# Linear-attention layer with layer norms, conditional modulation and a residual

A Trainium2 kernel in raw Bass, and a series of changes to it. Each change is traced through the code, then its result is given.

The rows are taken in `G` groups of 512, each of `T` = 4 tiles of 128 rows, and every engine runs its own stream through `steps`, whose `body(i, ...)` prepares group `i + 1` (N), projects group `i` (F), does attention for group `i - 1` (B) and the output for group `i - 2` (O). Tensor forms transposes, projections and attention products in eight PSUM banks, of which `bv_[0]` and `bv_[1]` serve the query/value tiles and also the output product. Scalar does exponentials, tanh and copies, vector does maxima, subtractions, statistics and the residual, Pool does the normalisation constants, and sync moves `x` in and results out. `x_all` holds every group, most other working buffers are single or two-deep by parity of `i`, and counting semaphores such as `qv_d`, `v_d`, `qsub_d`, `o_d` and `res_d` order writers and readers. The first and last steps are unrolled with integer counts, and the steps between run in a hardware loop, where the counts are register expressions.

## The inputs

The reference program's inputs, by name, type and shape:

~~~text
x: float32 [128, 64, 256]
cond_2048: float32 [128, 512]
mask_BxSx1_fk1: float32 [128, 64, 1]
L0_cond_ln_w: float32 [256]
L0_cond_ln_b: float32 [256]
L0_cond_Wq: float32 [256, 256]
L0_cond_bq: float32 [256]
L0_cond_Wk: float32 [256, 256]
L0_cond_bk: float32 [256]
L0_cond_Wv: float32 [256, 256]
L0_cond_bv: float32 [256]
L0_cond_W_emb: float32 [512, 512]
L0_cond_b_emb: float32 [512]
L0_cond_ln2_w: float32 [256]
L0_cond_ln2_b: float32 [256]
L0_cond_W_out: float32 [256, 256]
L0_cond_b_out: float32 [256]
~~~

## The kernel

This version passes the check below.

~~~python
import numpy as np
import concourse.bass as bass
from concourse import mybir
from contextlib import ExitStack
def build_layer(nc, x, cond_t, mask_cols, mask_rows, ln_w, ln_b, wq, bq, wk, bk, wv, bv, w_emb, b_emb,
                ln2_w, ln2_b, w_out, b_out, out):
    fp32 = mybir.dt.float32
    f32r = mybir.dt.float32r
    ALU = mybir.AluOpType
    ACT = mybir.ActivationFunctionType
    AX = mybir.AxisListType
    P = 128
    ROWS, D = x.shape
    BATCH, SEQ = mask_rows.shape
    HEADS = 8
    DH = D // HEADS
    C = D // P
    HC = HEADS // C
    GT = 512
    G = ROWS // GT
    T = GT // P
    GB = GT // SEQ
    E = cond_t.shape[0]
    EC = E // P
    AW = DH + 1
    EPS = 1e-5
    ctx = ExitStack()
    with ctx:
        def sb(name, shape, dt=fp32):
            return ctx.enter_context(nc.sbuf_tensor(name, shape, dt))
        def sem(name):
            return ctx.enter_context(nc.semaphore(name))
        x_all = sb("x_all", [P, G, T * D])
        w_k = sb("w_k", [P, C, D])
        w_qv_hi = sb("w_qv_hi", [P, C, 2 * D], f32r)
        w_qv_lo = sb("w_qv_lo", [P, C, 2 * D], f32r)
        w_k_hi = sb("w_k_hi", [P, C, D], f32r)
        w_k_lo = sb("w_k_lo", [P, C, D], f32r)
        w_o = sb("w_o", [P, C, D])
        bo_all = sb("bo_all", [P, D])
        ident = sb("ident", [P, P])
        mod_scale = sb("mod_scale", [P, C, BATCH])
        mod_shift = sb("mod_shift", [P, C, BATCH])
        mask_c = sb("mask_c", [P, ROWS // P])
        n_row = sb("n_row", [2, ROWS], f32r)
        ones2 = sb("ones2", [2, P], f32r)
        neg_half = sb("neg_half", [P, T])
        emb = sb("emb", [P, 2 * C, BATCH])
        lnw = sb("lnw", [P, C])
        lnb = sb("lnb", [P, C])
        ln2w = sb("ln2w", [P, C])
        ln2b = sb("ln2b", [P, C])
        b_e = sb("b_e", [P, 2 * C])
        brow = sb("brow", [1, 3 * D])
        fold = sb("fold", [P, C, P])
        inv_row = sb("inv_row", [1, P])
        mask_r = sb("mask_r", [P, SEQ])
        n_hi = sb("n_hi", [P, SEQ], f32r)
        n_lo = sb("n_lo", [P, SEQ], f32r)
        xstat = sb("xstat", [P, T, 6])
        xmv = sb("xmv", [P, T, 2])
        xr = sb("xr", [P, 4, T])
        xhat = sb("xhat", [P, 2, T, D])
        xt_hi = sb("xt_hi", [P, C, GT], f32r)
        xt_lo = sb("xt_lo", [P, C, GT], f32r)
        kmax = sb("kmax", [P, C, GB])
        k_t = sb("k_t", [P, 2, C, GT])
        qmax = sb("qmax", [P, T, HEADS])
        q_s = sb("q_s", [P, 2, T, D])
        v_s = sb("v_s", [P, 2, T, HEADS, AW])
        e_k = sb("e_k", [P, T, D])
        kv = sb("kv", [P, GB, C, HC * AW])
        rk = sb("rk", [P, 2, GB // 2, C])
        q_t = sb("q_t", [P, C, GT])
        rq = sb("rq", [P, T, HEADS])
        y_s = sb("y_s", [P, T, D])
        ystat = sb("ystat", [P, T, 6])
        ymv = sb("ymv", [P, T, 2])
        yr = sb("yr", [P, 4, T])
        z_s = sb("z_s", [P, C, GT])
        th = sb("th", [P, C, GT])
        h_s = sb("h_s", [P, 2, C, GT])
        w_qv = q_t
        w_e = h_s[:, :, :, :].rearrange("p a c n -> p (a c) n")
        cond = th[:, 0, :].rearrange("p (c b) -> p c b", c=EC)
        tanh_c = th[:, 1, :].rearrange("p (c b) -> p c b", c=EC)
        def bank(name):
            return ctx.enter_context(nc.psum_tensor(name, [P, 512], fp32))
        bt = [bank("bt0"), bank("bt1")]
        be = [bank("be0"), bank("be1")]
        bk_ = [bank("bk0"), bank("bk1")]
        bv_ = [bank("bv0"), bank("bv1")]
        w_in = sem("w_in")
        m_in = sem("m_in")
        c_in = sem("c_in")
        n_rows_in = sem("n_rows_in")
        x_in = [sem("x_in0"), sem("x_in1")]
        stored = sem("stored")
        pool_init = sem("pool_init")
        id_zero = sem("id_zero")
        fold_ready = sem("fold_ready")
        beta_done = sem("beta_done")
        tanh_c_ready = sem("tanh_c_ready")
        silu_c_ready = sem("silu_c_ready")
        emb_done = sem("emb_done")
        n_ready = sem("n_ready")
        setup_v = sem("setup_v")
        weights_ready = sem("weights_ready")
        mod_ready = sem("mod_ready")
        xstat_d = sem("xstat_d")
        xmv_d = sem("xmv_d")
        xr_d = sem("xr_d")
        xhat_d = sem("xhat_d")
        xt_d = sem("xt_d")
        hi_d = sem("hi_d")
        lo_d = sem("lo_d")
        k_d = sem("k_d")
        kmax_d = sem("kmax_d")
        ksub_d = sem("ksub_d")
        kexp_d = sem("kexp_d")
        qv_d = sem("qv_d")
        v_d = sem("v_d")
        qmax_d = sem("qmax_d")
        qsub_d = sem("qsub_d")
        qexp_d = sem("qexp_d")
        ekt_d = sem("ekt_d")
        ek_d = sem("ek_d")
        att_d = sem("att_d")
        rk_d = sem("rk_d")
        kv_d = sem("kv_d")
        eqt_d = sem("eqt_d")
        qt_d = sem("qt_d")
        y_d = sem("y_d")
        rq_d = sem("rq_d")
        ys_d = sem("ys_d")
        ystat_d = sem("ystat_d")
        ymv_d = sem("ymv_d")
        yr_d = sem("yr_d")
        yhat_d = sem("yhat_d")
        yt_d = sem("yt_d")
        zs_d = sem("zs_d")
        z_d = sem("z_d")
        th_d = sem("th_d")
        h_d = sem("h_d")
        xb_d = sem("xb_d")
        o_d = sem("o_d")
        res_d = sem("res_d")
        block = ctx.enter_context(nc.Block())
        def wait(eng, s, n):
            if isinstance(n, int) and n <= 0:
                return
            eng.wait_ge(s, n)
        def wait_apart(eng, s, n):
            wait(eng, s, n)
            if not isinstance(n, int):
                eng.nop(nofuse=True)
        def steps(eng, body):
            def at(i):
                body(i, i % 2, i + 1 < G, 0 <= i < G, 0 <= i - 1 < G, 0 <= i - 2 < G)
            for i in (-1, 0, 1, 2):
                at(i)
            with eng.Fori(1, G // 2 - 1) as turn:
                body(2 * turn + 1, 1, True, True, True, True)
                body(2 * turn + 2, 0, True, True, True, True)
            for i in range(G - 1, G + 2):
                at(i)
        x_h = x.rearrange("(g t p) d -> g p t d", t=T, p=P)
        o_h = out.rearrange("(g t p) d -> g p t d", t=T, p=P)
        def group_of(tensor, g):
            return tensor[:, g:g + 1, :] if isinstance(g, int) else tensor[:, bass.ds(g, 1), :]
        def span(g, n):
            return slice(g * n, g * n + n) if isinstance(g, int) else bass.ds(g * n, n)
        @block.sync
        def _(sp):
            def load_x(g, parity):
                sp.dma_start(group_of(x_all, g).rearrange("p g (t d) -> p (g t) d", t=T),
                             x_h[span(g, 1)].rearrange("g p t d -> p (g t) d")).then_inc(x_in[parity], 16)
            load_x(0, 0)
            sp.dma_start(w_qv[:, :, 0:D], wq.rearrange("(c p) n -> p c n", p=P)).then_inc(w_in, 16)
            sp.dma_start(w_qv[:, :, D:2 * D], wv.rearrange("(c p) n -> p c n", p=P)).then_inc(w_in, 16)
            sp.dma_start(w_k[:, :, :], wk.rearrange("(c p) n -> p c n", p=P)).then_inc(w_in, 16)
            load_x(1, 1)
            sp.dma_start(w_o[:, :, :], w_out.rearrange("(c p) n -> p c n", p=P)).then_inc(w_in, 16)
            sp.dma_start(bo_all[:, :], b_out[None, :].broadcast_to([P, D])).then_inc(w_in, 16)
            def store(g):
                wait(sp, res_d, 2 * g + 2)
                sp.dma_start(o_h[span(g, 1)].rearrange("g p t d -> p (g t) d"),
                             group_of(x_all, g).rearrange("p g (t d) -> p (g t) d", t=T)).then_inc(stored, 16)
            def body(i, par, N, F, B, O):
                if N and not (isinstance(i, int) and i < 1):
                    wait(sp, xstat_d, 4 * i)
                    load_x(i + 1, 1 - par)
                if O and not (isinstance(i, int) and i < 3):
                    store(i - 3)
            steps(sp, body)
            store(G - 1)
            sp.wait_ge(stored, 16 * G)
        @block.gpsimd
        def _(pool):
            for dst, src in ((lnw, ln_w), (lnb, ln_b), (ln2w, ln2_w), (ln2b, ln2_b), (b_e, b_emb)):
                pool.dma_start(dst[:, :], src).then_inc(m_in, 16)
            pool.dma_start(brow[:, 0:D], bq[None, :]).then_inc(m_in, 16)
            pool.dma_start(brow[:, D:2 * D], bv[None, :]).then_inc(m_in, 16)
            pool.dma_start(brow[:, 2 * D:3 * D], bk[None, :]).then_inc(m_in, 16)
            pool.dma_start(mask_c[:, :], mask_cols).then_inc(m_in, 16)
            pool.dma_start(mask_r[:, :], mask_rows).then_inc(m_in, 16)
            pool.memset(ident[:, :], 0.0).then_inc(id_zero, 1)
            pool.memset(neg_half[:, :], -0.5).then_inc(pool_init, 1)
            pool.wait_ge(id_zero, 1)
            pool.affine_select(out=ident[:, :], in_=ident[:, :], compare_op=ALU.not_equal, fill=1.0, base=0,
                               pattern=[[-1, P]], channel_multiplier=1).then_inc(pool_init, 1)
            pool.memset(inv_row[:, :], 1.0 / D).then_inc(pool_init, 1)
            pool.memset(ones2[:, :].bitcast(fp32), 1.0).then_inc(pool_init, 1)
            pool.memset(v_s[:, :, :, :, DH:AW], 1.0).then_inc(pool_init, 1)
            pool.memset(kv[:, :, :, :], 0.0).then_inc(pool_init, 1)
            def body(i, par, N, F, B, O):
                if O:
                    g = i - 2
                    if isinstance(g, int) and g == 0:
                        pool.wait_ge(mod_ready, C)
                    for c in range(C):
                        wait(pool, zs_d, 2 * g + c + 1)
                        nc.gpsimd.tensor_tensor(
                            z_s[:, c, :].rearrange("p (b s) -> p b s", s=SEQ),
                            z_s[:, c, :].rearrange("p (b s) -> p b s", s=SEQ),
                            mod_shift[:, c, span(g, GB)].unsqueeze(2).broadcast_to([P, GB, SEQ]),
                            ALU.add).then_inc(z_d, 1)
                if N:
                    g = i + 1
                    if isinstance(g, int) and g == 0:
                        pool.wait_ge(pool_init, 1)
                    wait(pool, xhat_d, 4 * g)
                    wait_apart(pool, xmv_d, 4 * g + 4)
                    nc.gpsimd.tensor_scalar(xr[:, 0, :], xmv[:, :, 1], 1.0, EPS, ALU.mult, ALU.add).then_inc(xr_d, 1)
                    wait(pool, xr_d, 4 * g + 1)
                    nc.gpsimd.tensor_tensor(xr[:, 1, :], xr[:, 0, :], neg_half[:, :], ALU.pow).then_inc(xr_d, 1)
                    wait(pool, xr_d, 4 * g + 2)
                    nc.gpsimd.tensor_tensor(xr[:, 2, :], xmv[:, :, 0], xr[:, 1, :], ALU.mult).then_inc(xr_d, 1)
                    wait_apart(pool, xr_d, 4 * g + 3)
                    nc.gpsimd.tensor_scalar(xr[:, 3, :], xr[:, 2, :], -1.0, 1.0, ALU.mult, ALU.add).then_inc(xr_d, 1)
                if F:
                    g = i
                    if isinstance(g, int) and g == 0:
                        pool.wait_ge(w_in, 80)
                    wait(pool, xhat_d, 4 * g + 4)
                    xg = group_of(x_all, g).rearrange("p g (t d) -> p (g t) d", t=T)
                    nc.gpsimd.tensor_tensor(xg, xg, bo_all[:, :].unsqueeze(1).broadcast_to([P, T, D]),
                                            ALU.add).then_inc(xb_d, 1)
                if B:
                    g = i - 1
                    wait(pool, yhat_d, 4 * g)
                    wait_apart(pool, ymv_d, 4 * g + 4)
                    nc.gpsimd.tensor_scalar(yr[:, 0, :], ymv[:, :, 1], 1.0, EPS, ALU.mult, ALU.add).then_inc(yr_d, 1)
                    wait(pool, yr_d, 4 * g + 1)
                    nc.gpsimd.tensor_tensor(yr[:, 1, :], yr[:, 0, :], neg_half[:, :], ALU.pow).then_inc(yr_d, 1)
                    wait(pool, yr_d, 4 * g + 2)
                    nc.gpsimd.tensor_tensor(yr[:, 2, :], ymv[:, :, 0], yr[:, 1, :], ALU.mult).then_inc(yr_d, 1)
                    wait_apart(pool, yr_d, 4 * g + 3)
                    nc.gpsimd.tensor_scalar(yr[:, 3, :], yr[:, 2, :], -1.0, 0.0, ALU.mult, ALU.add).then_inc(yr_d, 1)
                    wait_apart(pool, yr_d, 4 * g + 4)
                    for t in range(T):
                        nc.gpsimd.tensor_scalar(y_s[:, t, :], y_s[:, t, :], yr[:, 1, t:t + 1], yr[:, 3, t:t + 1],
                                                ALU.mult, ALU.add).then_inc(yhat_d, 1)
            steps(pool, body)
        @block.scalar
        def _(act):
            act.dma_start(cond[:, :, :], cond_t.rearrange("(c p) b -> p c b", p=P)).then_inc(c_in, 16)
            act.dma_start(w_e[:, :, :], w_emb.rearrange("(c p) n -> p c n", p=P)).then_inc(c_in, 16)
            act.wait_ge(c_in, 32)
            nc.scalar.activation(tanh_c[:, :, :], cond[:, :, :], ACT.Tanh, scale=0.5).then_inc(tanh_c_ready, 1)
            act.wait_ge(n_ready, 2)
            act.dma_start(n_row[0:1, :].bitcast(fp32).rearrange("o (b s) -> o b s", s=SEQ),
                          n_hi[:, :].bitcast(fp32)).then_inc(n_rows_in, 16)
            act.dma_start(n_row[1:2, :].bitcast(fp32).rearrange("o (b s) -> o b s", s=SEQ),
                          n_lo[:, :].bitcast(fp32)).then_inc(n_rows_in, 16)
            def v_tile(i, par, t):
                wait(act, qv_d, 4 * i + t + 1)
                if t == 0:
                    wait(act, att_d, i - 1)
                nc.scalar.activation(v_s[:, par, t, :, 0:DH],
                                     bv_[t % 2][:, D:2 * D].rearrange("p (h d) -> p h d", d=DH), ACT.Copy,
                                     scale=mask_c[:, i * T + t:i * T + t + 1] if isinstance(i, int)
                                     else mask_c[:, bass.ds(i * T + t, 1)]).then_inc(v_d, 1)
            def kv_blocks(g, e):
                wait(act, rk_d, 2 * g + e + 1)
                if e == 0:
                    wait(act, y_d, 4 * g)
                for h in range(HC):
                    rows = slice(h * DH, h * DH + DH)
                    nc.scalar.activation(
                        kv[rows, e:GB:2, :, h * AW:h * AW + AW],
                        be[e][rows, 0:GB // 2 * C * AW].rearrange("p (b c n) -> p b c n", c=C, n=AW),
                        ACT.Copy).then_inc(kv_d, 1)
            def body(i, par, N, F, B, O):
                if F:
                    for c in range(C):
                        wait(act, xt_d, 2 * i + c + 1)
                        wait(act, qv_d, 4 * i)
                        nc.scalar.activation(xt_hi[:, c, :], bt[c][:, :], ACT.Copy).then_inc(hi_d, 1)
                if B:
                    g = i - 1
                    for e in range(2):
                        wait(act, ekt_d, 2 * g + e + 1)
                        wait(act, att_d, g)
                        nc.scalar.activation(e_k[:, 2 * e:2 * e + 2, :].rearrange("p t d -> p (t d)"), be[e][:, :],
                                             ACT.Copy).then_inc(ek_d, 1)
                if O:
                    g = i - 2
                    for c in range(C):
                        wait(act, z_d, 2 * g + c + 1)
                        wait(act, h_d, 2 * g)
                        nc.scalar.activation(th[:, c, :], z_s[:, c, :], ACT.Tanh, scale=0.5).then_inc(th_d, 1)
                if F:
                    for c in range(C):
                        wait(act, ksub_d, 2 * i + c + 1)
                        nc.scalar.activation(k_t[:, par, c, :], k_t[:, par, c, :], ACT.Exp).then_inc(kexp_d, 1)
                if B:
                    kv_blocks(i - 1, 0)
                if F:
                    v_tile(i, par, 0)
                if B:
                    kv_blocks(i - 1, 1)
                if F:
                    v_tile(i, par, 1)
                if N:
                    g = i + 1
                    wait(act, xr_d, 4 * g + 4)
                    wait(act, xt_d, 2 * g - 2)
                    for t in range(T):
                        nc.scalar.activation(xhat[:, 1 - par, t, :],
                                             group_of(x_all, g)[:, :, t * D:t * D + D].rearrange("p g n -> p (g n)"),
                                             ACT.Identity, scale=xr[:, 1, t:t + 1],
                                             bias=xr[:, 3, t:t + 1]).then_inc(xhat_d, 1)
                if F:
                    v_tile(i, par, 2)
                    v_tile(i, par, 3)
                    for e in range(2):
                        wait(act, qsub_d, 4 * i + 2 * e + 2)
                        q2 = q_s[:, par, 2 * e:2 * e + 2, :].rearrange("p t d -> p (t d)")
                        nc.scalar.activation(q2, q2, ACT.Exp).then_inc(qexp_d, 1)
            act.wait_ge(m_in, 160)
            steps(act, body)
        @block.vector
        def _(dve):
            done = [0]
            def link(ins):
                done[0] += 1
                ins.then_inc(setup_v, 1)
                dve.wait_ge(setup_v, done[0])
            def x_stats(g, parity):
                first = isinstance(g, int)
                wait(dve, x_in[parity], 16 * (g // 2 + 1) if first else 8 * (g - parity) + 16)
                wait(dve, xr_d, 4 * g)
                for t in range(T):
                    nc.vector.bn_stats(xstat[:, t, :], group_of(x_all, g)[:, :, t * D:t * D + D]
                                       .rearrange("p g n -> p (g n)")).then_inc(xstat_d, 1)
                for t in range(T):
                    wait_apart(dve, xstat_d, 4 * g + t + 1)
                    nc.vector.bn_aggr(xmv[:, t, :], xstat[:, t, :]).then_inc(xmv_d, 1)
            def setup():
                dve.wait_ge(m_in, 160)
                dve.wait_ge(pool_init, 6)
                link(nc.vector.tensor_tensor(lnb[:, :], lnb[:, :], lnw[:, :], ALU.subtract))
                link(nc.vector.memset(fold[:, :, :], 1.0))
                for c in range(C):
                    nc.vector.tensor_scalar(fold[:, c, :], fold[:, c, :], lnb[:, c:c + 1], 1.0 / D,
                                            ALU.mult, ALU.mult).then_inc(fold_ready, 1)
                link(nc.vector.tensor_scalar(mask_r[:, :], mask_r[:, :], -1.0, 1.0, ALU.mult, ALU.add))
                link(nc.vector.tensor_scalar(mask_r[:, :], mask_r[:, :], -1000000.0, None, ALU.mult))
                nc.vector.tensor_copy(n_hi[:, :], mask_r[:, :]).then_inc(n_ready, 1)
                dve.wait_ge(n_ready, 1)
                nc.vector.tensor_tensor(n_lo[:, :], mask_r[:, :], n_hi[:, :].bitcast(fp32),
                                        ALU.subtract).then_inc(n_ready, 1)
                dve.wait_ge(w_in, 80)
                dve.wait_ge(beta_done, 1)
                for c in range(C):
                    link(nc.vector.scalar_tensor_tensor(w_qv[:, c, :], w_qv[:, c, :], lnw[:, c:c + 1], bv_[0][:, :],
                                                        ALU.mult, ALU.add))
                    link(nc.vector.scalar_tensor_tensor(w_k[:, c, :], w_k[:, c, :], lnw[:, c:c + 1],
                                                        bk_[0][:, 0:D], ALU.mult, ALU.add))
                for w, hi, lo in ((w_qv, w_qv_hi, w_qv_lo), (w_k, w_k_hi, w_k_lo)):
                    link(nc.vector.tensor_copy(hi[:, :, :], w[:, :, :]))
                    nc.vector.tensor_tensor(lo[:, :, :], w[:, :, :], hi[:, :, :].bitcast(fp32),
                                            ALU.subtract).then_inc(weights_ready, 1)
                nc.vector.tensor_scalar(w_o[:, :, :], w_o[:, :, :], 0.5, None, ALU.mult).then_inc(weights_ready, 1)
                dve.wait_ge(tanh_c_ready, 1)
                nc.vector.scalar_tensor_tensor(tanh_c[:, :, :], tanh_c[:, :, :], 1.0, cond[:, :, :],
                                               ALU.add, ALU.mult).then_inc(silu_c_ready, 1)
                dve.wait_ge(emb_done, 1)
                for j in range(2 * C):
                    last = nc.vector.tensor_scalar(emb[:, j, :], bk_[1][:, j * BATCH:(j + 1) * BATCH], 0.5,
                                                   b_e[:, j:j + 1], ALU.mult, ALU.add)
                link(last)
                link(nc.vector.tensor_scalar(emb[:, 0:C, :], emb[:, 0:C, :], 1.0, None, ALU.add))
                for c in range(C):
                    nc.vector.tensor_scalar(mod_scale[:, c, :], emb[:, c, :], ln2w[:, c:c + 1], None,
                                            ALU.mult)
                    nc.vector.scalar_tensor_tensor(mod_shift[:, c, :], emb[:, c, :], ln2b[:, c:c + 1],
                                                   emb[:, C + c, :], ALU.mult, ALU.add).then_inc(mod_ready, 1)
            def q_tile(i, par, t):
                wait(dve, v_d, 4 * i + t + 1)
                q = bv_[t % 2][:, 0:D].rearrange("p (h d) -> p h d", d=DH)
                wait(dve, qsub_d, 4 * i + t - 3)
                nc.vector.tensor_reduce(out=qmax[:, t, :], in_=q, axis=AX.X, op=ALU.max).then_inc(qmax_d, 1)
                if t == 0:
                    wait(dve, eqt_d, 2 * i - 2)
                wait(dve, qmax_d, 4 * i + t + 1)
                nc.vector.tensor_tensor(q_s[:, par, t, :].rearrange("p (h d) -> p h d", d=DH), q,
                                        qmax[:, t, :].unsqueeze(2).broadcast_to([P, HEADS, DH]),
                                        ALU.subtract).then_inc(qsub_d, 1)
            def body(i, par, N, F, B, O):
                if O:
                    g = i - 2
                    for c in range(C):
                        wait(dve, yt_d, 2 * g + c + 1)
                        wait(dve, h_d, 2 * g)
                        nc.vector.tensor_tensor(
                            z_s[:, c, :].rearrange("p (b s) -> p b s", s=SEQ),
                            be[c][:, :].rearrange("p (b s) -> p b s", s=SEQ),
                            mod_scale[:, c, span(g, GB)].unsqueeze(2).broadcast_to([P, GB, SEQ]),
                            ALU.mult).then_inc(zs_d, 1)
                if F:
                    for c in range(C):
                        wait(dve, hi_d, 2 * i + c + 1)
                        nc.vector.tensor_tensor(xt_lo[:, c, :], bt[c][:, :], xt_hi[:, c, :].bitcast(fp32),
                                                ALU.subtract).then_inc(lo_d, 1)
                if N:
                    x_stats(i + 1, 1 - par)
                if F:
                    for c in range(C):
                        wait(dve, k_d, 2 * i + c + 1)
                        wait(dve, ksub_d, 2 * i + c - 1)
                        kk = bk_[c][:, :].rearrange("p (b s) -> p b s", s=SEQ)
                        nc.vector.tensor_reduce(out=kmax[:, c, :], in_=kk, axis=AX.X, op=ALU.max).then_inc(kmax_d, 1)
                        wait(dve, kmax_d, 2 * i + c + 1)
                        if c == 0:
                            wait(dve, ekt_d, 2 * i - 2)
                        nc.vector.tensor_tensor(k_t[:, par, c, :].rearrange("p (b s) -> p b s", s=SEQ), kk,
                                                kmax[:, c, :].unsqueeze(2).broadcast_to([P, GB, SEQ]),
                                                ALU.subtract).then_inc(ksub_d, 1)
                if O:
                    g = i - 2
                    for c in range(C):
                        wait(dve, th_d, 2 * g + c + 1)
                        nc.vector.scalar_tensor_tensor(h_s[:, par, c, :], th[:, c, :], 1.0, z_s[:, c, :],
                                                       ALU.add, ALU.mult).then_inc(h_d, 1)
                if B:
                    g = i - 1
                    wait(dve, att_d, g + 1)
                    wait(dve, qt_d, 2 * g)
                    for e in range(2):
                        sums = be[e][:, 0:GB // 2 * C * AW].rearrange("p (b c n) -> p b c n", c=C, n=AW)
                        nc.vector.reciprocal(rk[:, e, :, :], sums[:, :, :, DH]).then_inc(rk_d, 1)
                if F:
                    q_tile(i, par, 0)
                    q_tile(i, par, 1)
                if B:
                    g = i - 1
                    wait(dve, rk_d, 2 * g + 2)
                    wait(dve, y_d, 4 * g)
                    for c in range(C):
                        wait(dve, eqt_d, 2 * g + c + 1)
                        nc.vector.tensor_tensor(
                            q_t[:, c, :].rearrange("p (b e s) -> p b e s", e=2, s=SEQ),
                            bt[c][:, :].rearrange("p (b e s) -> p b e s", e=2, s=SEQ),
                            rk[:, :, :, c].rearrange("p e b -> p b e").unsqueeze(3)
                            .broadcast_to([P, GB // 2, 2, SEQ]), ALU.mult).then_inc(qt_d, 1)
                if F:
                    q_tile(i, par, 2)
                if B:
                    g = i - 1
                    for t in range(T):
                        yb = (be[t] if t < 2 else bt[t - 2])[:, 0:C * HC * AW].rearrange("p (h n) -> p h n", n=AW)
                        wait(dve, y_d, 4 * g + t + 1)
                        wait(dve, ys_d, 4 * g + t - 3)
                        nc.vector.reciprocal(rq[:, t, :], yb[:, :, DH]).then_inc(rq_d, 1)
                        if t == 0:
                            wait(dve, yt_d, 2 * g)
                        wait(dve, rq_d, 4 * g + t + 1)
                        nc.vector.tensor_tensor(y_s[:, t, :].rearrange("p (h d) -> p h d", d=DH), yb[:, :, 0:DH],
                                                rq[:, t, :].unsqueeze(2).broadcast_to([P, HEADS, DH]),
                                                ALU.mult).then_inc(ys_d, 1)
                    wait(dve, yr_d, 4 * g)
                    for t in range(T):
                        wait(dve, ys_d, 4 * g + t + 1)
                        nc.vector.bn_stats(ystat[:, t, :], y_s[:, t, :]).then_inc(ystat_d, 1)
                    for t in range(T):
                        wait_apart(dve, ystat_d, 4 * g + t + 1)
                        nc.vector.bn_aggr(ymv[:, t, :], ystat[:, t, :]).then_inc(ymv_d, 1)
                if F:
                    q_tile(i, par, 3)
                if O:
                    g = i - 2
                    wait(dve, xb_d, g + 1)
                    for e in range(2):
                        wait(dve, o_d, 2 * g + e + 1)
                        xg = group_of(x_all, g)[:, :, 2 * e * D:2 * e * D + 2 * D].rearrange("p g n -> p (g n)")
                        nc.vector.tensor_tensor(xg, bv_[e][:, :], xg, ALU.add).then_inc(res_d, 1)
            setup()
            steps(dve, body)
        @block.tensor
        def _(pe):
            def mm(dst, lhsT, rhs, start, stop):
                return nc.tensor.matmul(dst, lhsT, rhs, start=start, stop=stop)
            pe.wait_ge(w_in, 80)
            pe.wait_ge(fold_ready, C)
            for dst, w, b0, n in ((bv_[0], w_qv, 0, 2 * D), (bk_[0], w_k, 2 * D, D)):
                for c in range(C):
                    mm(dst[:, 0:n], fold[:, c, :], w[:, c, :], c == 0, False)
                last = mm(dst[:, 0:n], inv_row[:, :], brow[:, b0:b0 + n], False, True)
            last.then_inc(beta_done, 1)
            pe.wait_ge(silu_c_ready, 1)
            pe.wait_ge(c_in, 32)
            for j in range(2 * C):
                for c in range(EC):
                    last = mm(bk_[1][:, j * BATCH:(j + 1) * BATCH], w_e[:, c, j * P:(j + 1) * P], tanh_c[:, c, :],
                              c == 0, c == EC - 1)
            last.then_inc(emb_done, 1)
            def qv_tile(i, t):
                if t < 2:
                    wait(pe, qsub_d, 4 * i + t - 1)
                    wait(pe, res_d, 2 * (i - 3) + t + 1)
                else:
                    wait(pe, qsub_d, 4 * i + t - 1)
                tok = slice(t * P, t * P + P)
                parts = [(xt_hi, w_qv_hi), (xt_hi, w_qv_lo), (xt_lo, w_qv_hi)]
                for n, (a, w) in enumerate(parts):
                    for c in range(C):
                        last = mm(bv_[t % 2][:, :], a[:, c, tok], w[:, c, :], n + c == 0,
                                  n == len(parts) - 1 and c == C - 1)
                last.then_inc(qv_d, 1)
            def body(i, par, N, F, B, O):
                if F:
                    for c in range(C):
                        if c == 0:
                            wait(pe, xhat_d, 4 * i + 4)
                        wait(pe, ys_d, 4 * (i - 2) + c + 3)
                        for t in range(T):
                            last = nc.tensor.transpose(bt[c][:, t * P:t * P + P], xhat[:, par, t, c * P:c * P + P],
                                                       ident[:, :])
                        last.then_inc(xt_d, 1)
                if B:
                    g = i - 1
                    wait(pe, kexp_d, 2 * g + 2)
                    for e in range(2):
                        wait(pe, zs_d, 2 * (g - 1) + e + 1)
                        for t in (2 * e, 2 * e + 1):
                            for c in range(C):
                                last = nc.tensor.transpose(be[e][:, (t % 2) * D + c * P:(t % 2) * D + c * P + P],
                                                           k_t[:, 1 - par, c, t * P:t * P + P], ident[:, :])
                        last.then_inc(ekt_d, 1)
                if F:
                    for c in range(C):
                        out_c = slice(c * P, c * P + P)
                        wait_apart(pe, ksub_d, 2 * i + c - 1)
                        mm(bk_[c][:, :], ones2[:, :], n_row[:, span(i, GT)], True, False)
                        wait(pe, hi_d, 2 * i + 2)
                        for j in range(C):
                            mm(bk_[c][:, :], w_k_hi[:, j, out_c], xt_hi[:, j, :], False, False)
                            mm(bk_[c][:, :], w_k_lo[:, j, out_c], xt_hi[:, j, :], False, False)
                        wait(pe, lo_d, 2 * i + 2)
                        for j in range(C):
                            last = mm(bk_[c][:, :], w_k_hi[:, j, out_c], xt_lo[:, j, :], False, j == C - 1)
                        last.then_inc(k_d, 1)
                if B:
                    g = i - 1
                    wait(pe, ek_d, 2 * g + 2)
                    wait_apart(pe, v_d, 4 * g + 4)
                    for b in range(GB):
                        t, e = b // 2, b % 2
                        rows = slice(e * SEQ, e * SEQ + SEQ)
                        for c in range(C):
                            col = (t * C + c) * AW
                            for h in range(HC):
                                ch = c * P + h * DH
                                last = mm(be[e][h * DH:h * DH + DH, col:col + AW], e_k[rows, t, ch:ch + DH],
                                          v_s[rows, 1 - par, t, c * HC + h, :], True, True)
                    last.then_inc(att_d, 1)
                if F:
                    qv_tile(i, 0)
                    qv_tile(i, 1)
                if B:
                    g = i - 1
                    wait(pe, qexp_d, 2 * g + 2)
                    for c in range(C):
                        wait(pe, lo_d, 2 * (g + 1) + c + 1 if F else 2 * G)
                        for t in range(T):
                            last = nc.tensor.transpose(bt[c][:, t * P:t * P + P], q_s[:, 1 - par, t, c * P:c * P + P],
                                                       ident[:, :])
                        last.then_inc(eqt_d, 1)
                if F:
                    qv_tile(i, 2)
                if B:
                    g = i - 1
                    wait(pe, kv_d, 8 * g + 8)
                    wait(pe, qt_d, 2 * g + 2)
                    for t in range(T):
                        yb = be[t] if t < 2 else bt[t - 2]
                        for c in range(C):
                            for e in range(2):
                                last = mm(yb[e * SEQ:e * SEQ + SEQ, c * HC * AW:(c + 1) * HC * AW],
                                          q_t[:, c, t * P + e * SEQ:t * P + e * SEQ + SEQ], kv[:, 2 * t + e, c, :],
                                          True, True)
                        last.then_inc(y_d, 1)
                if F:
                    qv_tile(i, 3)
                if O:
                    g = i - 2
                    wait(pe, h_d, 2 * g + 2)
                    for e in range(2):
                        if F:
                            wait(pe, qsub_d, 4 * i + 3 + e)
                        for t in (2 * e, 2 * e + 1):
                            for c in range(C):
                                last = mm(bv_[e][:, (t % 2) * D:(t % 2) * D + D], h_s[:, par, c, t * P:t * P + P],
                                          w_o[:, c, :], c == 0, c == C - 1)
                        last.then_inc(o_d, 1)
                if B:
                    g = i - 1
                    wait(pe, yhat_d, 4 * g + 4)
                    for c in range(C):
                        wait(pe, ys_d, 4 * g + c + 1)
                        for t in range(T):
                            last = nc.tensor.transpose(be[c][:, t * P:t * P + P], y_s[:, t, c * P:c * P + P],
                                                       ident[:, :])
                        last.then_inc(yt_d, 1)
            pe.wait_ge(pool_init, 6)
            pe.wait_ge(n_rows_in, 32)
            pe.wait_ge(weights_ready, 3)
            steps(pe, body)
_ARGS = ["x", "cond_t", "mask_cols", "mask_rows", "ln_w", "ln_b", "wq", "bq", "wk", "bk", "wv", "bv", "w_emb",
         "b_emb", "ln2_w", "ln2_b", "w_out", "b_out"]
def kernel(x, cond_2048, mask_BxSx1_fk1, L0_cond_ln_w, L0_cond_ln_b, L0_cond_Wq, L0_cond_bq, L0_cond_Wk, L0_cond_bk,
           L0_cond_Wv, L0_cond_bv, L0_cond_W_emb, L0_cond_b_emb, L0_cond_ln2_w, L0_cond_ln2_b, L0_cond_W_out,
           L0_cond_b_out):
    import concourse.bacc as _bacc
    from concourse.bass_utils import run_bass_kernel_spmd as _run
    b, s, d = x.shape
    P = 128
    def columns(v):
        return np.ascontiguousarray(np.asarray(v).reshape(-1, P).T)
    mask = np.asarray(mask_BxSx1_fk1)
    arrays = [np.asarray(x).reshape(b * s, d), np.ascontiguousarray(np.asarray(cond_2048).T), columns(mask.reshape(-1)),
              mask.reshape(b, s), columns(L0_cond_ln_w), columns(L0_cond_ln_b), L0_cond_Wq, L0_cond_bq, L0_cond_Wk,
              L0_cond_bk, L0_cond_Wv, L0_cond_bv, L0_cond_W_emb, columns(L0_cond_b_emb), columns(L0_cond_ln2_w),
              columns(L0_cond_ln2_b), L0_cond_W_out, L0_cond_b_out]
    nc = _bacc.Bacc("TRN2", target_bir_lowering=False, num_devices=1)
    feed, args = {}, []
    for name, a in zip(_ARGS, arrays):
        a = np.ascontiguousarray(a)
        feed[f"in_{name}"] = a
        args.append(nc.dram_tensor(f"in_{name}", a.shape, mybir.dt.from_np(a.dtype), kind="ExternalInput").ap())
    out = nc.dram_tensor("out_0", (b * s, d), mybir.dt.float32, kind="ExternalOutput").ap()
    build_layer(nc, *args, out)
    r = _run(nc, [feed], core_ids=[0])
    return r.results[0]["out_0"].reshape(b, s, d)
~~~

## The check

Each version is built for the chip and then run in the instruction-level simulator with its race detector on. The run must end, and the outputs must be finite and agree with the reference within bounds. A version can fail by a data race (a PSUM bank conflict among them), a semaphore race, a deadlock, NaN or inf, wrong values, a read of memory that it has not written, or a refusal by the build. The simulator fills memory that was never written with NaN and refuses most reads of bytes that still belong to an earlier tile.

## Change 1, to the kernel above

This one passes the check and is taken as given; a later change starts from it.

~~~diff
--- before.py
+++ after.py
@@ -255,9 +255,9 @@
                     nc.gpsimd.tensor_tensor(yr[:, 1, :], yr[:, 0, :], neg_half[:, :], ALU.pow).then_inc(yr_d, 1)
                     wait(pool, yr_d, 4 * g + 2)
                     nc.gpsimd.tensor_tensor(yr[:, 2, :], ymv[:, :, 0], yr[:, 1, :], ALU.mult).then_inc(yr_d, 1)
-                    wait_apart(pool, yr_d, 4 * g + 3)
+                    wait(pool, yr_d, 4 * g + 3)
                     nc.gpsimd.tensor_scalar(yr[:, 3, :], yr[:, 2, :], -1.0, 0.0, ALU.mult, ALU.add).then_inc(yr_d, 1)
-                    wait_apart(pool, yr_d, 4 * g + 4)
+                    wait(pool, yr_d, 4 * g + 4)
                     for t in range(T):
                         nc.gpsimd.tensor_scalar(y_s[:, t, :], y_s[:, t, :], yr[:, 1, t:t + 1], yr[:, 3, t:t + 1],
                                                 ALU.mult, ALU.add).then_inc(yhat_d, 1)
@@ -355,7 +355,7 @@
                     nc.vector.bn_stats(xstat[:, t, :], group_of(x_all, g)[:, :, t * D:t * D + D]
                                        .rearrange("p g n -> p (g n)")).then_inc(xstat_d, 1)
                 for t in range(T):
-                    wait_apart(dve, xstat_d, 4 * g + t + 1)
+                    wait(dve, xstat_d, 4 * g + t + 1)
                     nc.vector.bn_aggr(xmv[:, t, :], xstat[:, t, :]).then_inc(xmv_d, 1)
             def setup():
                 dve.wait_ge(m_in, 160)
~~~

## Change 2, to the kernel above

~~~diff
--- before.py
+++ after.py
@@ -151,18 +151,17 @@
                 return
             eng.wait_ge(s, n)
         def wait_apart(eng, s, n):
+            eng.wait_ge(pool_init, 6)
             wait(eng, s, n)
-            if not isinstance(n, int):
-                eng.nop(nofuse=True)
         def steps(eng, body):
             def at(i):
                 body(i, i % 2, i + 1 < G, 0 <= i < G, 0 <= i - 1 < G, 0 <= i - 2 < G)
-            for i in (-1, 0, 1, 2):
+            for i in (-1, 0, 1):
                 at(i)
             with eng.Fori(1, G // 2 - 1) as turn:
+                body(2 * turn, 0, True, True, True, True)
                 body(2 * turn + 1, 1, True, True, True, True)
-                body(2 * turn + 2, 0, True, True, True, True)
-            for i in range(G - 1, G + 2):
+            for i in range(G - 2, G + 2):
                 at(i)
         x_h = x.rearrange("(g t p) d -> g p t d", t=T, p=P)
         o_h = out.rearrange("(g t p) d -> g p t d", t=T, p=P)
@@ -182,18 +181,16 @@
             load_x(1, 1)
             sp.dma_start(w_o[:, :, :], w_out.rearrange("(c p) n -> p c n", p=P)).then_inc(w_in, 16)
             sp.dma_start(bo_all[:, :], b_out[None, :].broadcast_to([P, D])).then_inc(w_in, 16)
-            def store(g):
-                wait(sp, res_d, 2 * g + 2)
-                sp.dma_start(o_h[span(g, 1)].rearrange("g p t d -> p (g t) d"),
-                             group_of(x_all, g).rearrange("p g (t d) -> p (g t) d", t=T)).then_inc(stored, 16)
             def body(i, par, N, F, B, O):
-                if N and not (isinstance(i, int) and i < 1):
-                    wait(sp, xstat_d, 4 * i)
-                    load_x(i + 1, 1 - par)
-                if O and not (isinstance(i, int) and i < 3):
-                    store(i - 3)
+                if F and (not isinstance(i, int) or i + 2 < G):
+                    wait(sp, xstat_d, 4 * i + 1)
+                    load_x(i + 2, par)
+                if O:
+                    g = i - 2
+                    wait(sp, res_d, 2 * g + 2)
+                    sp.dma_start(o_h[span(g, 1)].rearrange("g p t d -> p (g t) d"),
+                                 group_of(x_all, g).rearrange("p g (t d) -> p (g t) d", t=T)).then_inc(stored, 16)
             steps(sp, body)
-            store(G - 1)
             sp.wait_ge(stored, 16 * G)
         @block.gpsimd
         def _(pool):
@@ -229,8 +226,8 @@
                     g = i + 1
                     if isinstance(g, int) and g == 0:
                         pool.wait_ge(pool_init, 1)
-                    wait(pool, xhat_d, 4 * g)
-                    wait_apart(pool, xmv_d, 4 * g + 4)
+                    wait(pool, xmv_d, 4 * g + 4)
+                    wait_apart(pool, xhat_d, 4 * g)
                     nc.gpsimd.tensor_scalar(xr[:, 0, :], xmv[:, :, 1], 1.0, EPS, ALU.mult, ALU.add).then_inc(xr_d, 1)
                     wait(pool, xr_d, 4 * g + 1)
                     nc.gpsimd.tensor_tensor(xr[:, 1, :], xr[:, 0, :], neg_half[:, :], ALU.pow).then_inc(xr_d, 1)
@@ -248,8 +245,8 @@
                                             ALU.add).then_inc(xb_d, 1)
                 if B:
                     g = i - 1
-                    wait(pool, yhat_d, 4 * g)
-                    wait_apart(pool, ymv_d, 4 * g + 4)
+                    wait(pool, ymv_d, 4 * g + 4)
+                    wait_apart(pool, yhat_d, 4 * g)
                     nc.gpsimd.tensor_scalar(yr[:, 0, :], ymv[:, :, 1], 1.0, EPS, ALU.mult, ALU.add).then_inc(yr_d, 1)
                     wait(pool, yr_d, 4 * g + 1)
                     nc.gpsimd.tensor_tensor(yr[:, 1, :], yr[:, 0, :], neg_half[:, :], ALU.pow).then_inc(yr_d, 1)
@@ -518,8 +515,7 @@
             last.then_inc(emb_done, 1)
             def qv_tile(i, t):
                 if t < 2:
-                    wait(pe, qsub_d, 4 * i + t - 1)
-                    wait(pe, res_d, 2 * (i - 3) + t + 1)
+                    wait(pe, res_d, 2 * (i - 2) + t)
                 else:
                     wait(pe, qsub_d, 4 * i + t - 1)
                 tok = slice(t * P, t * P + P)
~~~

The change makes `wait_apart` wait on `pool_init` first and drops its `nop`, starts the loop one step earlier, prefetches `x` two groups ahead, and rewrites `qv_tile`'s guard. Two things are to be checked: whether every `res_d` count `qv_tile` awaits is reachable without tensor work queued behind that wait, and whether the register-valued wait ending `wait_apart` can directly precede each instruction it guards.

In step `i` tensor's stream holds `qv_tile(i, 0)` to `qv_tile(i, 3)` and only then, under `if O`, the products of group `i - 2` that raise `o_d`. Vector raises `res_d` twice per group, at the end of step `i`, behind all four `q_tile` calls and behind `wait(dve, o_d, 2 * g + e + 1)`. For `t` = 0 the new line `wait(pe, res_d, 2 * (i - 2) + t)` asks for the groups up to `i - 3`; for `t` = 1 it asks for one residual of group `i - 2`. In steps 0 and 1 the counts are negative and `wait` returns. In step 2 they are 0 and 1.

Tensor stops at the 1 with `qv_d` at 9. Scalar's `v_tile(2, par, 1)` needs `qv_d` 10, so `v_d` stays at 9. Vector's `q_tile(2, par, 1)` needs `v_d` 10, so it never reaches the residual, and `res_d` stays at 0. The circle is closed.

The wait that ends `wait_apart` is a `wait_ge` of its own before instructions it already guarded, and it has no part in this.

Verdict: it deadlocks.

Result: the version deadlocked.

~~~text
DeadlockException: Deadlock detected!
simulate(): machine quiescent with 17 timeline(s) still parked — deadlock:
  Core 0: ACT waits for PE, PE waits for DVE, DVE waits for ACT.
  The program has branches, so an instruction said to be still to come may never run.
  Core 0: ACT is stuck at I-3212 (FusedRegOps, just before kernel.py:277): qv_d (Sem129) is 9 and must be >= 10. PE I-2341 (Matmult, kernel.py:501) adds 1 on each pass of its loop, and PE is stuck in that loop at I-2343; 15 more instructions would add to it.
  Core 0: PE is stuck at I-2343 (Matmult, kernel.py:501): res_d (Sem155) is 0 and must be >= 1. DVE I-1394 (TensorTensor, kernel.py:495) would add 1, but comes 48 instructions after I-1303, where DVE is stuck; 11 more instructions would add to it.
[cut]
~~~

## Change 3, to the kernel above

~~~diff
--- before.py
+++ after.py
@@ -152,8 +152,7 @@
             eng.wait_ge(s, n)
         def wait_apart(eng, s, n):
             wait(eng, s, n)
-            if not isinstance(n, int):
-                eng.nop(nofuse=True)
+            eng.wait_ge(pool_init, 6)
         def steps(eng, body):
             def at(i):
                 body(i, i % 2, i + 1 < G, 0 <= i < G, 0 <= i - 1 < G, 0 <= i - 2 < G)
~~~

The change replaces the conditional `nop` at the end of `wait_apart` with a wait for `pool_init` to reach 6. Two things are to be checked: whether the constant `pool_init` wait keeps the register-valued wait ahead of it separate from the guarded instruction, and whether `pool_init` can reach 6 at every call of `wait_apart`, Pool's own included, without depending on work behind that call.

In the loop `n` is a register expression, and `wait_apart` now emits `wait(eng, s, n)` followed by `eng.wait_ge(pool_init, 6)`. The guarded `tensor_scalar`, `bn_aggr` or `matmul` comes after the second call, whose count is the constant 6. The register-valued wait is therefore one whole wait away from it. In unrolled steps with `n <= 0` the inner `wait` returns and only the constant wait remains.

`pool_init` has six increments: the memset of `neg_half`, the `affine_select` on `ident`, and the memsets of `inv_row`, `ones2`, `v_s` and `kv`. All six stand in Pool's stream before `steps(pool, body)`. The one wait among them, `pool.wait_ge(id_zero, 1)`, is met by the memset of `ident` issued above it, so the six need no other engine. Pool's own calls of `wait_apart` lie inside `body`, behind the six. Vector passes `dve.wait_ge(pool_init, 6)` in `setup`, and tensor passes `pe.wait_ge(pool_init, 6)`, before their `steps`. The added wait is met at every call.

Verdict: it passes the check.

Result: the version passed the check.

## Change 4, to the kernel above

This one passes the check and is taken as given; a later change starts from it.

~~~diff
--- before.py
+++ after.py
@@ -229,8 +229,8 @@
                     g = i + 1
                     if isinstance(g, int) and g == 0:
                         pool.wait_ge(pool_init, 1)
-                    wait(pool, xhat_d, 4 * g)
-                    wait_apart(pool, xmv_d, 4 * g + 4)
+                    wait(pool, xmv_d, 4 * g + 4)
+                    wait_apart(pool, xhat_d, 4 * g)
                     nc.gpsimd.tensor_scalar(xr[:, 0, :], xmv[:, :, 1], 1.0, EPS, ALU.mult, ALU.add).then_inc(xr_d, 1)
                     wait(pool, xr_d, 4 * g + 1)
                     nc.gpsimd.tensor_tensor(xr[:, 1, :], xr[:, 0, :], neg_half[:, :], ALU.pow).then_inc(xr_d, 1)
~~~

## Change 5, on top of change 4

~~~diff
--- before.py
+++ after.py
@@ -151,18 +151,19 @@
                 return
             eng.wait_ge(s, n)
         def wait_apart(eng, s, n):
+            if not isinstance(n, int):
+                n = eng.snap(n)
+                eng.wait_ge(pool_init, 6)
             wait(eng, s, n)
-            if not isinstance(n, int):
-                eng.nop(nofuse=True)
         def steps(eng, body):
             def at(i):
                 body(i, i % 2, i + 1 < G, 0 <= i < G, 0 <= i - 1 < G, 0 <= i - 2 < G)
-            for i in (-1, 0, 1, 2):
+            for i in (-1, 0, 1):
                 at(i)
             with eng.Fori(1, G // 2 - 1) as turn:
+                body(2 * turn, 0, True, True, True, True)
                 body(2 * turn + 1, 1, True, True, True, True)
-                body(2 * turn + 2, 0, True, True, True, True)
-            for i in range(G - 1, G + 2):
+            for i in range(G - 2, G + 2):
                 at(i)
         x_h = x.rearrange("(g t p) d -> g p t d", t=T, p=P)
         o_h = out.rearrange("(g t p) d -> g p t d", t=T, p=P)
@@ -182,18 +183,16 @@
             load_x(1, 1)
             sp.dma_start(w_o[:, :, :], w_out.rearrange("(c p) n -> p c n", p=P)).then_inc(w_in, 16)
             sp.dma_start(bo_all[:, :], b_out[None, :].broadcast_to([P, D])).then_inc(w_in, 16)
-            def store(g):
-                wait(sp, res_d, 2 * g + 2)
-                sp.dma_start(o_h[span(g, 1)].rearrange("g p t d -> p (g t) d"),
-                             group_of(x_all, g).rearrange("p g (t d) -> p (g t) d", t=T)).then_inc(stored, 16)
             def body(i, par, N, F, B, O):
-                if N and not (isinstance(i, int) and i < 1):
-                    wait(sp, xstat_d, 4 * i)
-                    load_x(i + 1, 1 - par)
-                if O and not (isinstance(i, int) and i < 3):
-                    store(i - 3)
+                if F and (not isinstance(i, int) or i + 2 < G):
+                    wait(sp, xstat_d, 4 * i + 1)
+                    load_x(i + 2, par)
+                if O:
+                    g = i - 2
+                    wait(sp, res_d, 2 * g + 2)
+                    sp.dma_start(o_h[span(g, 1)].rearrange("g p t d -> p (g t) d"),
+                                 group_of(x_all, g).rearrange("p g (t d) -> p (g t) d", t=T)).then_inc(stored, 16)
             steps(sp, body)
-            store(G - 1)
             sp.wait_ge(stored, 16 * G)
         @block.gpsimd
         def _(pool):
@@ -248,8 +247,8 @@
                                             ALU.add).then_inc(xb_d, 1)
                 if B:
                     g = i - 1
-                    wait(pool, yhat_d, 4 * g)
-                    wait_apart(pool, ymv_d, 4 * g + 4)
+                    wait(pool, ymv_d, 4 * g + 4)
+                    wait_apart(pool, yhat_d, 4 * g)
                     nc.gpsimd.tensor_scalar(yr[:, 0, :], ymv[:, :, 1], 1.0, EPS, ALU.mult, ALU.add).then_inc(yr_d, 1)
                     wait(pool, yr_d, 4 * g + 1)
                     nc.gpsimd.tensor_tensor(yr[:, 1, :], yr[:, 0, :], neg_half[:, :], ALU.pow).then_inc(yr_d, 1)
@@ -518,8 +517,7 @@
             last.then_inc(emb_done, 1)
             def qv_tile(i, t):
                 if t < 2:
-                    wait(pe, qsub_d, 4 * i + t - 1)
-                    wait(pe, res_d, 2 * (i - 3) + t + 1)
+                    wait(pe, res_d, 2 * (i - 2) + t)
                 else:
                     wait(pe, qsub_d, 4 * i + t - 1)
                 tok = slice(t * P, t * P + P)
~~~

The change has `wait_apart` snap its count and wait on `pool_init` first, starts the loop one step earlier, prefetches `x` two groups ahead, reorders Pool's `yr` waits and rewrites `qv_tile`'s guard. Two things are to be checked: whether the snapped wait can directly precede each instruction it guards, and whether every `res_d` count `qv_tile` awaits is reachable without tensor work queued behind that wait.

For a register count `wait_apart` now takes `n = eng.snap(n)`, waits for `pool_init` to reach 6, and then calls `wait(eng, s, n)`. The snap fixes the count's value, and the closing `wait_ge` is still a call of its own in front of the guarded instruction. The six increments of `pool_init` all precede Pool's `steps`. This place holds.

In `qv_tile` the line `wait(pe, res_d, 2 * (i - 2) + t)` asks, for `t` = 1, for `2 * (i - 2) + 1`, the first residual of group `i - 2`. Vector raises that count at the end of step `i`, after `q_tile(i, par, 3)` and after an `o_d` that tensor raises behind `qv_tile(i, 3)` of the same step. In steps 0 and 1 the counts are negative and skipped; in step 2 the two counts are 0 and 1.

Tensor passes the 0, raises `qv_d` to 9 and stops at the 1. Scalar's `v_tile(2, par, 1)` needs `qv_d` 10, and `v_d` stays at 9. Vector's `q_tile(2, par, 1)` needs `v_d` 10, so the residual is not reached and `res_d` stays at 0. Each of the three engines waits for the next.

Verdict: it deadlocks.

Result: the version deadlocked.

~~~text
DeadlockException: Deadlock detected!
simulate(): machine quiescent with 17 timeline(s) still parked — deadlock:
  Core 0: DVE waits for ACT, ACT waits for PE, PE waits for DVE.
  The program has branches, so an instruction said to be still to come may never run.
  Core 0: DVE is stuck at I-1267 (RegisterAlu, just before kernel.py:403): v_d (Sem130) is 9 and must be >= 10. ACT I-617 (Activation, kernel.py:279) adds 1 on each pass of its loop, and ACT is stuck in that loop at I-3148; 15 more instructions would add to it.
  Core 0: ACT is stuck at I-3148 (FusedRegOps, just before kernel.py:279): qv_d (Sem129) is 9 and must be >= 10. PE I-2284 (Matmult, kernel.py:503) adds 1 on each pass of its loop, and PE is stuck in that loop at I-2286; 15 more instructions would add to it.
[cut]
~~~

## Change 6, on top of change 1

~~~diff
--- before.py
+++ after.py
@@ -150,19 +150,15 @@
             if isinstance(n, int) and n <= 0:
                 return
             eng.wait_ge(s, n)
-        def wait_apart(eng, s, n):
-            wait(eng, s, n)
-            if not isinstance(n, int):
-                eng.nop(nofuse=True)
         def steps(eng, body):
             def at(i):
                 body(i, i % 2, i + 1 < G, 0 <= i < G, 0 <= i - 1 < G, 0 <= i - 2 < G)
-            for i in (-1, 0, 1, 2):
+            for i in (-1, 0, 1):
                 at(i)
             with eng.Fori(1, G // 2 - 1) as turn:
+                body(2 * turn, 0, True, True, True, True)
                 body(2 * turn + 1, 1, True, True, True, True)
-                body(2 * turn + 2, 0, True, True, True, True)
-            for i in range(G - 1, G + 2):
+            for i in range(G - 2, G + 2):
                 at(i)
         x_h = x.rearrange("(g t p) d -> g p t d", t=T, p=P)
         o_h = out.rearrange("(g t p) d -> g p t d", t=T, p=P)
@@ -182,18 +178,16 @@
             load_x(1, 1)
             sp.dma_start(w_o[:, :, :], w_out.rearrange("(c p) n -> p c n", p=P)).then_inc(w_in, 16)
             sp.dma_start(bo_all[:, :], b_out[None, :].broadcast_to([P, D])).then_inc(w_in, 16)
-            def store(g):
-                wait(sp, res_d, 2 * g + 2)
-                sp.dma_start(o_h[span(g, 1)].rearrange("g p t d -> p (g t) d"),
-                             group_of(x_all, g).rearrange("p g (t d) -> p (g t) d", t=T)).then_inc(stored, 16)
             def body(i, par, N, F, B, O):
-                if N and not (isinstance(i, int) and i < 1):
-                    wait(sp, xstat_d, 4 * i)
-                    load_x(i + 1, 1 - par)
-                if O and not (isinstance(i, int) and i < 3):
-                    store(i - 3)
+                if F and (not isinstance(i, int) or i + 2 < G):
+                    wait(sp, xstat_d, 4 * i + 1)
+                    load_x(i + 2, par)
+                if O:
+                    g = i - 2
+                    wait(sp, res_d, 2 * g + 2)
+                    sp.dma_start(o_h[span(g, 1)].rearrange("g p t d -> p (g t) d"),
+                                 group_of(x_all, g).rearrange("p g (t d) -> p (g t) d", t=T)).then_inc(stored, 16)
             steps(sp, body)
-            store(G - 1)
             sp.wait_ge(stored, 16 * G)
         @block.gpsimd
         def _(pool):
@@ -229,14 +223,14 @@
                     g = i + 1
                     if isinstance(g, int) and g == 0:
                         pool.wait_ge(pool_init, 1)
+                    wait(pool, xmv_d, 4 * g + 4)
                     wait(pool, xhat_d, 4 * g)
-                    wait_apart(pool, xmv_d, 4 * g + 4)
                     nc.gpsimd.tensor_scalar(xr[:, 0, :], xmv[:, :, 1], 1.0, EPS, ALU.mult, ALU.add).then_inc(xr_d, 1)
                     wait(pool, xr_d, 4 * g + 1)
                     nc.gpsimd.tensor_tensor(xr[:, 1, :], xr[:, 0, :], neg_half[:, :], ALU.pow).then_inc(xr_d, 1)
                     wait(pool, xr_d, 4 * g + 2)
                     nc.gpsimd.tensor_tensor(xr[:, 2, :], xmv[:, :, 0], xr[:, 1, :], ALU.mult).then_inc(xr_d, 1)
-                    wait_apart(pool, xr_d, 4 * g + 3)
+                    wait(pool, xr_d, 4 * g + 3)
                     nc.gpsimd.tensor_scalar(xr[:, 3, :], xr[:, 2, :], -1.0, 1.0, ALU.mult, ALU.add).then_inc(xr_d, 1)
                 if F:
                     g = i
@@ -248,8 +242,8 @@
                                             ALU.add).then_inc(xb_d, 1)
                 if B:
                     g = i - 1
+                    wait(pool, ymv_d, 4 * g + 4)
                     wait(pool, yhat_d, 4 * g)
-                    wait_apart(pool, ymv_d, 4 * g + 4)
                     nc.gpsimd.tensor_scalar(yr[:, 0, :], ymv[:, :, 1], 1.0, EPS, ALU.mult, ALU.add).then_inc(yr_d, 1)
                     wait(pool, yr_d, 4 * g + 1)
                     nc.gpsimd.tensor_tensor(yr[:, 1, :], yr[:, 0, :], neg_half[:, :], ALU.pow).then_inc(yr_d, 1)
@@ -485,7 +479,7 @@
                         wait(dve, ys_d, 4 * g + t + 1)
                         nc.vector.bn_stats(ystat[:, t, :], y_s[:, t, :]).then_inc(ystat_d, 1)
                     for t in range(T):
-                        wait_apart(dve, ystat_d, 4 * g + t + 1)
+                        wait(dve, ystat_d, 4 * g + t + 1)
                         nc.vector.bn_aggr(ymv[:, t, :], ystat[:, t, :]).then_inc(ymv_d, 1)
                 if F:
                     q_tile(i, par, 3)
@@ -518,8 +512,7 @@
             last.then_inc(emb_done, 1)
             def qv_tile(i, t):
                 if t < 2:
-                    wait(pe, qsub_d, 4 * i + t - 1)
-                    wait(pe, res_d, 2 * (i - 3) + t + 1)
+                    wait(pe, res_d, 2 * (i - 2) + t)
                 else:
                     wait(pe, qsub_d, 4 * i + t - 1)
                 tok = slice(t * P, t * P + P)
@@ -552,7 +545,7 @@
                 if F:
                     for c in range(C):
                         out_c = slice(c * P, c * P + P)
-                        wait_apart(pe, ksub_d, 2 * i + c - 1)
+                        wait(pe, ksub_d, 2 * i + c - 1)
                         mm(bk_[c][:, :], ones2[:, :], n_row[:, span(i, GT)], True, False)
                         wait(pe, hi_d, 2 * i + 2)
                         for j in range(C):
@@ -565,7 +558,7 @@
                 if B:
                     g = i - 1
                     wait(pe, ek_d, 2 * g + 2)
-                    wait_apart(pe, v_d, 4 * g + 4)
+                    wait(pe, v_d, 4 * g + 4)
                     for b in range(GB):
                         t, e = b // 2, b % 2
                         rows = slice(e * SEQ, e * SEQ + SEQ)
~~~

The change removes `wait_apart` in favour of plain `wait`, starts the loop one step earlier, prefetches `x` two groups ahead, reorders Pool's statistics waits and rewrites `qv_tile`'s guard. Two things are to be checked: whether every `res_d` count `qv_tile` awaits is reachable without tensor work queued behind that wait, and whether the build accepts register-valued waits directly before the `tensor_scalar`, `bn_aggr` and `matmul` instructions.

Vector writes the residual of group `i - 2` last in step `i`, behind `q_tile(i, par, 3)` and `wait(dve, o_d, 2 * g + e + 1)`, and raises `res_d` twice per group. Tensor raises that `o_d` under `if O`, behind `qv_tile(i, 3)`. The new `wait(pe, res_d, 2 * (i - 2) + t)` asks for `2 * (i - 2)` at `t` = 0, which earlier steps supply, and for `2 * (i - 2) + 1` at `t` = 1, which only step `i` itself supplies. In steps 0 and 1 the counts are negative and `wait` returns; in step 2 they are 0 and 1.

`qv_tile(2, 0)` raises `qv_d` to 9, and tensor stops in `qv_tile(2, 1)` with `res_d` at 0. Scalar's `v_tile(2, par, 1)` needs `qv_d` 10, so `v_d` stays at 9. Vector's `q_tile(2, par, 1)` needs `v_d` 10 and never comes to the residual that would raise `res_d`. The three wait in a ring.

The plain waits before `tensor_scalar`, `bn_aggr` and `matmul` are each a separate `wait_ge` with the same counts as the calls they replace, so they neither cause nor break the ring.

Verdict: it deadlocks.

Result: the version deadlocked.

~~~text
DeadlockException: Deadlock detected!
simulate(): machine quiescent with 17 timeline(s) still parked — deadlock:
  Core 0: DVE waits for ACT, ACT waits for PE, PE waits for DVE.
  The program has branches, so an instruction said to be still to come may never run.
  Core 0: DVE is stuck at I-1253 (RegisterAlu, just before kernel.py:398): v_d (Sem130) is 9 and must be >= 10. ACT I-607 (Activation, kernel.py:274) adds 1 on each pass of its loop, and ACT is stuck in that loop at I-3116; 15 more instructions would add to it.
  Core 0: ACT is stuck at I-3116 (FusedRegOps, just before kernel.py:274): qv_d (Sem129) is 9 and must be >= 10. PE I-2255 (Matmult, kernel.py:498) adds 1 on each pass of its loop, and PE is stuck in that loop at I-2257; 15 more instructions would add to it.
[cut]
~~~
